# A change to a kernel

A Trainium2 kernel in Tile for eight cores. Each change is traced through the code before it is run; then its result is given, and at the end why.

## The inputs

From the reference program:

~~~python
kernel_name = 'mk_vit_tower_postln_d1_tok_img1024_r4_1ee1a2'
~~~

The reference program's inputs, by name, type and shape, before any split over the cores:

~~~text
x: bfloat16 [64, 3, 96, 96]
L0_tok_W: bfloat16 [256, 768]
L0_tok_b: bfloat16 [256]
L0_tok_cls_token: bfloat16 [1, 1, 256]
L0_tok_pos_enc: bfloat16 [1, 37, 256]
L0_attn_W_in: bfloat16 [1024, 256]
L0_attn_conv_w: bfloat16 [512, 1, 4]
L0_attn_conv_b: bfloat16 [512]
L0_attn_W_x: bfloat16 [33, 512]
L0_attn_W_dt: bfloat16 [512, 1]
L0_attn_b_dt: bfloat16 [512]
L0_attn_A_log: bfloat16 [512, 16]
L0_attn_D_param: bfloat16 [512]
L0_attn_W_out: bfloat16 [256, 512]
L0_ffn_gate_w: bfloat16 [32, 256]
L0_ffn_expert_gate: bfloat16 [32, 128, 256]
L0_ffn_expert_up: bfloat16 [32, 128, 256]
L0_ffn_expert_down: bfloat16 [32, 256, 128]
L0_ffn_shared_gate_w: bfloat16 [128, 256]
L0_ffn_shared_up_w: bfloat16 [128, 256]
L0_ffn_shared_down_w: bfloat16 [256, 128]
~~~

## The kernel

This version passes the check below.

~~~python
import concourse.bass as bass
import concourse.tile as tile
from concourse import mybir
F32 = mybir.dt.float32
F32R = mybir.dt.float32r
BF = mybir.dt.bfloat16
AF = mybir.ActivationFunctionType
OP = mybir.AluOpType
AX = mybir.AxisListType
NB, T = 8, 37
NT = NB * T
D, DI, S = 256, 512, 16
E, I = 32, 128
GROUPS = [(0, 4), (4, 8)]
NG = 4 * T
UNITS = [(0, 3), (3, 3), (6, 2), (8, 3), (11, 3), (14, 2)]
def input_shard_spec():
    return {"x": (("core_a", "core_b", "hbm"), None, None, None)}
def kernel(tc, ins, outs):
    nc = tc.nc
    ins = {k: v[tuple(slice(None) for _ in v.shape)] for k, v in ins.items()}
    out = outs[0][:, :, :]
    P = 128
    ctx = []
    def pool(**kw):
        cm = tc.tile_pool(**kw)
        p = cm.__enter__()
        ctx.append(cm)
        return p
    cst = pool(name="cst", bufs=1)
    drp = pool(name="drp", bufs=1, space=bass.MemoryType.DRAM)
    ps = pool(name="ps", bufs=2, space=bass.MemoryType.PSUM)
    psd = pool(name="psd", bufs=3, space=bass.MemoryType.PSUM)
    psy = pool(name="psy", bufs=2, space=bass.MemoryType.PSUM)
    psa = pool(name="psa", bufs=1, space=bass.MemoryType.PSUM)
    dap = pool(name="dap", bufs=1)
    fs = pool(name="fs", bufs=1)
    frc = tc.tile_pool(name="fr", bufs=1)
    fr = frc.__enter__()
    tags = {id(ps): "mm", id(psd): "dbu", id(psy): "y", id(psa): "acc"}
    rot = {"cyc": [ps, psd, psy, psd, ps, psd, psy, psa], "i": 0}
    def psum(shape, dt=F32, p=None):
        if p is None:
            p = rot["cyc"][rot["i"] % len(rot["cyc"])]
            rot["i"] += 1
        full = [128, 512] if dt == F32 else [128, 1024]
        tag = tags[id(p)]
        t = p.tile(full, dt, tag=tag, name=tag)
        n = 1
        for k in shape[1:]:
            n *= k
        v = t[0:shape[0], 0:n]
        if len(shape) == 3:
            v = v.rearrange("p (a b) -> p a b", b=shape[2])
        elif len(shape) == 4:
            v = v.rearrange("p (a b c) -> p a b c", b=shape[2], c=shape[3])
        return v
    mm = nc.tensor.matmul
    man = tc.manual_schedule()
    man.__enter__()
    x = ins["x"]
    idf = cst.tile([P, P], F32, name="idf")
    nc.vector.memset(idf[:], 0.0)
    nc.gpsimd.affine_select(out=idf[:], in_=idf[:], compare_op=OP.not_equal, fill=1.0, base=0,
                            pattern=[[-1, P]], channel_multiplier=1)
    xs = fr.tile([96, 3, 8, 96], BF, name="xs")
    for c in range(3):
        nc.sync.dma_start(out=xs[:, c].rearrange("p i w -> p (i w)"),
                          in_=x[:, c].rearrange("b (r i) w -> b r (i w)", i=8))
    cvr = fr.tile([P, 4, 4], BF, name="cvr")
    alog = fr.tile([P, 4, 16], BF, name="alog")
    wxs = fr.tile([33, 512], BF, name="wxs")
    sm = [fr.tile([P, 4], BF, name="sm%d" % j) for j in range(4)]
    def vec(n):
        a = ins[n]
        return a.rearrange("(k p) o -> p (k o)", p=P) if len(a.shape) == 2 else a.rearrange("(k p) -> p k", p=P)
    posb = fr.tile([97, 256], BF, name="posb")
    nc.vector.memset(posb[:], 0.0)
    with nc.allow_non_contiguous_dma("small per-channel vectors"):
        nc.scalar.dma_start(out=alog[:], in_=ins["L0_attn_A_log"].rearrange("(k p) s -> p k s", p=P))
        nc.gpsimd.dma_start(out=cvr[:], in_=ins["L0_attn_conv_w"].rearrange("(k p) o c -> p k (o c)", p=P))
        nc.gpsimd.dma_start(out=posb[0:37, :], in_=ins["L0_tok_pos_enc"][0])
        nc.gpsimd.dma_start(out=posb[64:65, :], in_=ins["L0_tok_b"].unsqueeze(0))
        nc.gpsimd.dma_start(out=posb[96:97, :], in_=ins["L0_tok_cls_token"][0])
        nc.gpsimd.dma_start(out=wxs[:], in_=ins["L0_attn_W_x"][:, :])
        nc.gpsimd.dma_start(out=sm[0][:], in_=vec("L0_attn_conv_b"))
        nc.gpsimd.dma_start(out=sm[1][:], in_=vec("L0_attn_W_dt"))
        nc.gpsimd.dma_start(out=sm[2][:], in_=vec("L0_attn_b_dt"))
        nc.gpsimd.dma_start(out=sm[3][:], in_=vec("L0_attn_D_param"))
    tokWT = fr.tile([P, 6, 256], BF, name="tokWT")
    winT = fr.tile([P, 2, 1024], BF, name="winT")
    woT = cst.tile([P, 4, 256], BF, name="woT")
    gwT = cst.tile([P, 2, 32], BF, name="gwT")
    nc.sync.dma_start_transpose(out=tokWT[:], in_=ins["L0_tok_W"][:, :])
    nc.sync.dma_start_transpose(out=winT[:], in_=ins["L0_attn_W_in"][:, :])
    nc.sync.dma_start_transpose(out=woT[:], in_=ins["L0_attn_W_out"][:, :])
    nc.sync.dma_start_transpose(out=gwT[:], in_=ins["L0_ffn_gate_w"][:, :])
    wgT = cst.tile([P, 2, 33, 128], BF, name="wgT")
    wuT = cst.tile([P, 2, 33, 128], BF, name="wuT")
    wdT = cst.tile([P, 33, 256], BF, name="wdT")
    EC = 4
    wjobs = []
    for e0 in range(0, E, EC):
        for w, n in ((wgT, "L0_ffn_expert_gate"), (wuT, "L0_ffn_expert_up")):
            wjobs.append((w[:, :, e0:e0 + EC, :].rearrange("p k e i -> p k (e i)"),
                          ins[n][e0:e0 + EC].rearrange("e i d -> (e i) d")))
        wjobs.append((wdT[:, e0:e0 + EC, :].rearrange("p e d -> p (e d)").unsqueeze(1),
                      ins["L0_ffn_expert_down"][e0:e0 + EC].rearrange("e d i -> (e d) i")))
    wjobs.append((wgT[:, :, 32, :], ins["L0_ffn_shared_gate_w"][:, :]))
    wjobs.append((wuT[:, :, 32, :], ins["L0_ffn_shared_up_w"][:, :]))
    wjobs.append((wdT[:, 32:33, :], ins["L0_ffn_shared_down_w"][:, :]))
    def wload(k):
        for _ in range(k):
            o_, i_ = wjobs.pop(0)
            nc.sync.dma_start_transpose(out=o_, in_=i_)
    wload(8)
    nhalf = cst.tile([P, 2], F32, name="nhalf")
    nc.gpsimd.memset(nhalf[:], -0.5)
    zb = fr.tile([P, 512], BF, name="zb")
    nc.vector.memset(zb[:], 0.0)
    pwm = psum([P, 512], F32, psa)
    def warm(n, cols=512):
        for _ in range(n):
            mm(pwm[:, 0:cols], lhsT=zb[:, 0:P], rhs=zb[:, 0:cols], start=True, stop=True, skip_group_check=True)
    warm(7)
    idb = cst.tile([P, P], BF, name="idb")
    nc.vector.tensor_copy(idb[:], idf[:])
    xdh = fr.tile([P, 4, 8, 40], BF, name="xdh")
    xdl = fr.tile([P, 4, 8, 40], BF, name="xdl")
    for t_ in (xdh, xdl):
        nc.vector.memset(t_[:].rearrange("p a b t -> p (a b) t")[:, :, 0:3], 0.0)
    oh = fr.tile([97, 8, 37], BF, name="oh")
    nc.vector.memset(oh[:], 0.0)
    nc.vector.tensor_copy(oh[0:37], idb[0:37, 0:37].unsqueeze(1).to_broadcast([37, 8, 37]))
    nc.vector.memset(oh[64:65, :, 1:37], 1.0)
    nc.vector.memset(oh[96:97, :, 0:1], 1.0)
    wxBC = fr.tile([P, 4, P], BF, name="wxBC")
    nc.vector.memset(wxBC[:], 0.0)
    A = cst.tile([P, 4, 16], F32, name="A")
    nc.scalar.activation(A[:], alog[:], AF.Exp)
    dmy = fr.tile([P, 2], F32, name="dmy")
    dA0 = [dap.tile([P, 1, 8, NG], F32, tag="dS", name="dS", bufs=2) for _ in range(2)]
    dAJ = {(dt, hf): dap.tile([P, 2, 8, NG], F32, tag="dJ", name="dJ", bufs=4) for dt in (1, 2) for hf in range(2)}
    for t_ in dA0 + list(dAJ.values()):
        nc.gpsimd.memset(t_[:].rearrange("p g s n -> p (g s n)").rearrange("p (x t) -> p x t", t=T)[:, :, 0:1], 0.0)
    maskT = fs.tile([111, 37, 16], BF, name="maskT")
    nc.gpsimd.memset(maskT[:], 0.0)
    for k in range(3):
        nc.gpsimd.affine_select(out=maskT[:], in_=maskT[:], compare_op=OP.not_equal, fill=1.0, base=-37 * k,
                                pattern=[[-1, 37], [0, 16]], channel_multiplier=1)
    xT = fr.tile([P, 6, 48, 6], BF, name="xT")
    xr = fr.tile([96, 3, 6, 8, 16], BF, name="xr")
    cv = fr.tile([P, 4, 4], F32, name="cv")
    dconv = fr.tile([P, 16, P], BF, name="dconv")
    for c in range(3):
        nc.vector.tensor_copy(xr[:, c], xs[:, c].rearrange("p i (n j) -> p n i j", j=16))
    nc.vector.tensor_copy(cv[:], cvr[:])
    for c in range(3):
        pt = psum([P, 6, 96], BF)
        for nw in range(6):
            nc.tensor.transpose(pt[:, nw, :], xr[:, c, nw].rearrange("p i j -> p (i j)"), idb[0:96, 0:96])
        src = pt.rearrange("p n (m q) -> p q m n", q=2)
        nc.scalar.copy(xT[:, 2 * c], src[:, 0])
        nc.vector.tensor_copy(xT[:, 2 * c + 1], src[:, 1])
    nc.scalar.activation(dmy[:], idf[:, 0:2], AF.Silu)
    h0h = cst.tile([P, 2, NT], BF, name="h0h")
    h0l = cst.tile([P, 2, NT], BF, name="h0l")
    for k in range(0, 8):
        nc.vector.tensor_scalar(dconv[:, k, :], idb[:], cv[:, k // 4, k % 4:k % 4 + 1], None, op0=OP.mult)
    for m in range(2):
        ph = psum([P, 8, 37])
        mm(ph, lhsT=posb[:, m * 128:(m + 1) * 128], rhs=oh[:], start=True, stop=False)
        for f in range(6):
            mm(ph[:, :, 1:37], lhsT=tokWT[:, f, m * 128:(m + 1) * 128],
               rhs=xT[:, f].rearrange("p (b h) w -> p b (h w)", b=8), start=False, stop=(f == 5))
        phf = ph.rearrange("p b t -> p (b t)")
        nc.scalar.copy(h0h[:, m], phf)
        nc.vector.tensor_tensor(h0l[:, m], phf, h0h[:, m], op=OP.subtract)
    warm(2)
    for k in range(8, 16):
        nc.vector.tensor_scalar(dconv[:, k, :], idb[:], cv[:, k // 4, k % 4:k % 4 + 1], None, op0=OP.mult)
    def inproj(ms, pools=(None,) * 4):
        pf = [psum([P, 8, 37], F32, pools[i]) for i in range(len(ms))]
        for i_, hh in enumerate((h0h, h0l)):
            for k in range(2):
                for p_, m in zip(pf, ms):
                    mm(p_.rearrange("p b t -> p (b t)"), lhsT=winT[:, k, m * 128:(m + 1) * 128], rhs=hh[:, k],
                       start=(i_ == 0 and k == 0), stop=(i_ == 1 and k == 1))
        return pf
    u = fs.tile([P, 4, NT], F32, name="u")
    uh = cst.tile([P, 4, NT], BF, name="uh")
    ul = cst.tile([P, 4, NT], BF, name="ul")
    smf = cst.tile([P, 4, 4], F32, name="smf")
    pwx = psum([P, 4, 34], BF)
    for k in range(4):
        nc.tensor.transpose(pwx[:, k, 0:33], wxs[:, k * 128:(k + 1) * 128], idb[0:33, 0:33])
    wxT = fr.tile([P, 4, P], BF, name="wxT")
    pxs = inproj([0, 1]) + inproj([2, 3])
    for dt in range(4):
        nc.scalar.copy(xdh[:, dt, :, 3:40], pxs[dt])
        nc.vector.tensor_tensor(xdl[:, dt, :, 3:40], pxs[dt], xdh[:, dt, :, 3:40], op=OP.subtract)
    nc.vector.tensor_copy(wxT[:], pwx[:, :, 0:1].to_broadcast([P, 4, P]))
    nc.vector.tensor_copy(wxBC[:, :, 0:16], pwx[:, :, 1:17])
    nc.vector.tensor_copy(wxBC[:, :, 32:48], pwx[:, :, 17:33])
    for j in range(4):
        nc.gpsimd.tensor_copy(smf[:, :, j], sm[j][:])
    nc.gpsimd.tensor_scalar(A[:], A[:], -1.0, None, op0=OP.mult)
    pBC = psum([P, NT], F32, psa)
    pdt = psum([P, NT], F32, psy)
    def conv(dt):
        pc = psum([P, 8, 37], F32, (psd, ps)[dt % 2])
        n = 0
        for xx in (xdh, xdl):
            for k in range(4):
                mm(pc, lhsT=dconv[:, dt * 4 + k, :], rhs=xx[:, dt, :, k:k + 37], start=(n == 0), stop=(n == 7))
                n += 1
        nc.scalar.activation(u[:, dt], pc.rearrange("p b t -> p (b t)"), AF.Silu, bias=smf[:, dt, 0:1])
        nc.vector.tensor_copy(uh[:, dt], u[:, dt])
        nc.vector.tensor_tensor(ul[:, dt], u[:, dt], uh[:, dt], op=OP.subtract)
    def xproj(k):
        for i_, uu in enumerate((uh, ul)):
            mm(pBC, lhsT=wxBC[:, k], rhs=uu[:, k], start=(i_ == 0 and k == 0), stop=(i_ == 1 and k == 3))
            mm(pdt, lhsT=wxT[:, k], rhs=uu[:, k], start=(i_ == 0 and k == 0), stop=(i_ == 1 and k == 3))
    conv(0)
    conv(1)
    conv(2)
    xproj(0)
    conv(3)
    xproj(1)
    xproj(2)
    xproj(3)
    nc.scalar.activation(dmy[:], idf[:, 0:2], AF.Softplus)
    CS = fr.tile([48, NT], F32, name="CS")
    BS = fr.tile([16, 8, 3, 37], BF, name="BS")
    pB = pBC[0:16, :].rearrange("p (b t) -> p b t", b=8)
    nc.scalar.copy(CS[32:48, :], pBC[32:48, :])
    nc.vector.tensor_copy(BS[:, :, 0, :], pB)
    nc.vector.tensor_tensor(BS[:, :, 2, :], pB, BS[:, :, 0, :], op=OP.subtract)
    nc.vector.tensor_copy(BS[:, :, 1, :], BS[:, :, 0, :])
    cdr = drp.tile([16, NT], F32, name="cdr")
    nc.sync.dma_start(out=cdr[:, :], in_=CS[32:48, :])
    Cb = cst.tile([P, 16, NT], F32, name="Cb")
    for s0, s1 in ((0, 2), (2, 6), (6, 11), (11, 16)):
        nc.sync.dma_start(out=Cb[:, s0:s1].rearrange("p s n -> p (s n)"),
                          in_=cdr[s0:s1, :].rearrange("s n -> (s n)").partition_broadcast(P))
    wload(len(wjobs))
    delta = cst.tile([P, 4, NT], F32, name="delta")
    for dt in range(4):
        nc.scalar.activation(delta[:, dt], pdt, AF.Softplus, bias=smf[:, dt, 2:3], scale=smf[:, dt, 1:2])
    pBT = psum([111, 8, 16], BF, ps)
    for b in range(8):
        nc.tensor.transpose(pBT[:, b, :], BS[:, b].rearrange("p k t -> p (k t)"), idb[0:16, 0:16])
    BT = fs.tile([111, 8, 16], BF, name="BT")
    bd = cst.tile([111, 8, 37, 16], BF, name="bd")
    def mkbd(eng, b):
        eng.tensor_tensor(bd[:, b], maskT[:], BT[:, b].unsqueeze(1).to_broadcast([111, 37, 16]), op=OP.mult)
    duSs = {}
    duT = cst.tile([111, 4, 8, P], BF, name="duT")
    def du_split(dt, e1, e2, e3):
        du = fs.tile([P, NT], F32, tag="du", name="du", bufs=1)
        d3 = du[:].rearrange("p (b t) -> p b t", b=8)
        duS = duSs[dt] = fs.tile([P, 8, 3, 37], BF, tag="duS", name="duS", bufs=1)
        e1.tensor_tensor(du[:], delta[:, dt], u[:, dt], op=OP.mult)
        e1.tensor_copy(duS[:, :, 0, :], d3)
        e2.tensor_tensor(duS[:, :, 1, :], d3, duS[:, :, 0, :], op=OP.subtract)
        e3.tensor_copy(duS[:, :, 2, :], duS[:, :, 0, :])
    def du_tr(dt, p=None, eng=None):
        pT = psum([111, 8, 128], BF, p)
        for b in range(8):
            nc.tensor.transpose(pT[:, b, :], duSs[dt][:, b].rearrange("p k t -> p (k t)"), idb[:])
        if eng is nc.scalar:
            nc.scalar.copy(duT[:, dt], pT)
        else:
            nc.vector.tensor_copy(duT[:, dt], pT)
    dD = cst.tile([P, 4, P], BF, name="dD")
    for dt in range(4):
        nc.gpsimd.tensor_scalar(dD[:, dt, :], idb[:], smf[:, dt, 3:4], None, op0=OP.mult)
    nc.vector.tensor_copy(BT[:], pBT)
    mkbd(nc.gpsimd, 2)
    mkbd(nc.gpsimd, 3)
    du_split(0, nc.vector, nc.vector, nc.vector)
    mkbd(nc.vector, 0)
    du_tr(0, psd)
    mkbd(nc.vector, 1)
    du_split(1, nc.vector, nc.vector, nc.vector)
    pzs = inproj([4, 5], (ps, ps)) + inproj([6, 7], (psy, psa))
    rot["cyc"] = [ps]
    def expg(dt, hf, g=None):
        d4 = delta[:, dt].rearrange("p (g b t) -> p g b t", g=2, t=T)[:, :, :, 1:37]
        t_ = dA0[hf] if dt == 0 else dAJ[dt, hf]
        v = t_[:].rearrange("p g s (b t) -> p g s b t", t=T)
        for s in range(8):
            sc_ = A[:, dt, hf * 8 + s:hf * 8 + s + 1]
            if dt == 0:
                nc.scalar.activation(v[:, 0, s, :, 1:37], d4[:, g], AF.Exp, scale=sc_)
            else:
                nc.scalar.activation(v[:, :, s, :, 1:37], d4, AF.Exp, scale=sc_)
    def dAv(g, dt, s0, ns):
        hf, so = divmod(s0, 8)
        t_ = dA0[hf][:, 0] if dt == 0 else dAJ[dt, hf][:, g]
        return t_[:, so:so + ns].rearrange("p s n -> p (s n)")
    sz = cst.tile([P, 4, NT], F32, name="sz")
    for hf in range(2):
        expg(0, hf, 0)
        for dt in (2 * hf, 2 * hf + 1):
            nc.scalar.activation(sz[:, dt], pzs[dt].rearrange("p b t -> p (b t)"), AF.Tanh, scale=0.5)
    for dt in (1, 2):
        expg(dt, 0)
        expg(dt, 1)
    yzs = {}
    for g, (b0, b1) in enumerate(GROUPS):
        n = (b1 - b0) * T
        yzs[g] = (cst.tile([P, 4, n], BF, name="yh%d" % g), cst.tile([P, 4, n], BF, name="yl%d" % g))
    units = []
    for g, (b0, b1) in enumerate(GROUPS):
        units += [(g, dt, s0, ns) for dt in range(4) for s0, ns in UNITS]
    N0 = sum(1 for u_ in units if u_[0] == 0)
    N = len(units)
    def scan_all(hooks):
        pds, hcs, pys, pend = {}, {}, {}, []
        def dbu(i):
            g, dt, s0, ns = units[i]
            b0, b1 = GROUPS[g]
            nb = b1 - b0
            pd = psum([P, ns, nb, T], F32, psd)
            for b in range(nb):
                mm(pd[:, :, b, :], lhsT=duT[:, dt, b0 + b], rhs=bd[:, b0 + b, :, s0:s0 + ns].rearrange("p t s -> p s t"),
                   start=True, stop=True)
            pds[i] = pd
        def fold(eng, i):
            hc, k = hcs[i]
            eng.tensor_tensor(hc[:, 0:k // 2], hc[:, 0:k // 2], hc[:, k // 2:k], op=OP.add)
            hcs[i] = (hc, k // 2)
        def ysum(i):
            g, dt, s0, ns = units[i]
            b0, b1 = GROUPS[g]
            n = (b1 - b0) * T
            if s0 == 0:
                py = pys[g, dt] = psum([P, n], F32, psy)
                for i_, uu in enumerate((uh, ul)):
                    mm(py, lhsT=dD[:, dt], rhs=uu[:, dt, b0 * T:b1 * T], start=(i_ == 0), stop=False)
            py = pys[g, dt]
            hc, k = hcs.pop(i)
            last = s0 + ns == S
            for s in range(k):
                mm(py, lhsT=idf[:], rhs=hc[:, s], start=False, stop=(last and s == k - 1))
            if last:
                def fin_():
                    yh, yl = yzs[g]
                    yz = wk.tile([P, n], F32, tag="yz", name="yz", bufs=1)
                    nc.vector.scalar_tensor_tensor(yz[:], py, 0.5, sz[:, dt, b0 * T:b1 * T], op0=OP.mult, op1=OP.mult)
                    nc.vector.tensor_copy(yh[:, dt], yz[:])
                    nc.vector.tensor_tensor(yl[:, dt], yz[:], yh[:, dt], op=OP.subtract)
                pend.append(fin_)
        LAG = 2
        dbu(0)
        dbu(1)
        for i in range(N + LAG + 1):
            if i + 2 < N:
                dbu(i + 2)
            if i < N:
                g, dt, s0, ns = units[i]
                b0, b1 = GROUPS[g]
                n = (b1 - b0) * T
                h = wk.tile([P, 444], F32, tag="h", name="h", bufs=3)
                nc.vector.tensor_tensor_scan(
                    h[:, 0:ns * n], dAv(g, dt, s0, ns),
                    pds.pop(i).rearrange("p s b t -> p (s b t)"), 0.0, op0=OP.mult, op1=OP.add)
                hcf = wk.tile([P, 444], F32, tag="hc", name="hc", bufs=3)
                hc = hcf[:, 0:ns * n].rearrange("p (s n) -> p s n", n=n)
                nc.gpsimd.tensor_tensor(hc, h[:, 0:ns * n].rearrange("p (s n) -> p s n", n=n),
                                        Cb[:, s0:s0 + ns, b0 * T:b1 * T], op=OP.mult)
                hcs[i] = (hc, ns)
            while pend:
                pend.pop(0)()
            if 0 <= i - LAG < N:
                ysum(i - LAG)
            for f in hooks.get(i, ()):
                f()
            yield
    frc.__exit__(None, None, None)
    dap2 = pool(name="dap2", bufs=1, reuse_waits="tile")
    wk = pool(name="wk", bufs=2, reuse_waits="tile")
    for hf in range(2):
        dAJ[3, hf] = t_ = dap2.tile([P, 2, 8, NG], F32, tag="dJ", name="dJ", bufs=2)
        nc.gpsimd.memset(t_[:].rearrange("p g s n -> p (g s n)").rearrange("p (x t) -> p x t", t=T)[:, :, 0:1], 0.0)
    expg(3, 0)
    expg(3, 1)
    def mksz(dt):
        nc.vector.scalar_tensor_tensor(sz[:, dt], sz[:, dt], 1.0, pzs[dt].rearrange("p b t -> p (b t)"),
                                       op0=OP.add, op1=OP.mult)
    def step(gen, k=1):
        for _ in range(k):
            if next(gen, "end") == "end":
                return False
        return True
    V, G = nc.vector, nc.gpsimd
    hooks = {
        1: [lambda: mksz(0), lambda: mksz(1)],
        2: [lambda: du_tr(1, ps)],
        3: [lambda: mksz(2), lambda: mksz(3)],
        6: [lambda: du_split(2, V, V, V)],
        7: [lambda: expg(0, 0, 1), lambda: expg(0, 1, 1)],
        8: [lambda: du_tr(2, ps)],
        9: [lambda: mkbd(G, 4)],
        11: [lambda: du_split(3, V, V, V)],
        13: [lambda: du_tr(3, ps), lambda: mkbd(G, 5)],
        15: [lambda: step(p0)],
        16: [lambda: mkbd(G, 6)],
        19: [lambda: mkbd(G, 7)],
        20: [lambda: step(p0)],
        46: [lambda: step(p1)],
        47: [lambda: step(p1)],
    }
    st, hbl, hbl2, accs, ogs = {}, {}, {}, {}, {}
    def post(g, prot):
        b0, b1 = GROUPS[g]
        n = (b1 - b0) * T
        npair = (b1 - b0) // 2
        yh, yl = yzs[g]
        save = None
        h1 = wk.tile([74, npair, 256], F32, tag="h1", name="h1", bufs=1)
        hb = wk.tile([P, 2, n], BF, tag="hb%d" % g, name="hb", bufs=1)
        hl = wk.tile([P, 2, n], BF, tag="hl%d" % g, name="hl", bufs=1)
        hbl[g] = (hb, hl)
        mv = wk.tile([74, npair, 2], F32, tag="mv", name="mv", bufs=1)
        rs = wk.tile([74, npair], F32, tag="rs", name="rs", bufs=1)
        pA, pB_ = prot
        po2 = psum([74, npair, 256], F32, pA)
        pos = [po2[:, pr] for pr in range(npair)]
        def W(pr, ks):
            c0 = b0 * T + pr * 74
            po = pos[pr]
            if 0 in ks:
                for k in range(2):
                    for hh in (h0h, h0l):
                        mm(po[:, k * 128:(k + 1) * 128], lhsT=hh[:, k, c0:c0 + 74], rhs=idb[:],
                           start=(pr != 1 and k == 0 and hh is h0h), stop=False, skip_group_check=True)
            for k in ks:
                for yy in (yh, yl):
                    mm(po, lhsT=yy[:, k, pr * 74:(pr + 1) * 74], rhs=woT[:, k], start=False,
                       stop=(k == 3 and yy is yl), skip_group_check=True)
        for pr in range(npair):
            W(pr, (0, 1))
        yield
        for pr in range(npair):
            W(pr, (2,))
        yield
        for pr in range(npair):
            W(pr, (3,))
        pts = psum([P, npair, 2, 74], F32, pB_)
        yield
        for pr in range(npair):
            bs = wk.tile([74, 6], F32, tag="bs", name="bs")
            nc.vector.bn_stats(bs[:], pos[pr])
            nc.vector.bn_aggr(mv[:, pr], bs[:])
        nc.vector.tensor_scalar(mv[:, :, 1], mv[:, :, 1], 1e-5, None, op0=OP.add)
        nc.vector.tensor_scalar(mv[:, :, 0], mv[:, :, 0], -1.0, None, op0=OP.mult)
        yield
        nc.gpsimd.tensor_tensor(rs[:], mv[:, :, 1], nhalf[0:74, 0:1].to_broadcast([74, npair]), op=OP.pow)
        nc.gpsimd.tensor_tensor(mv[:, :, 0], mv[:, :, 0], rs[:], op=OP.mult)
        yield
        for pr in range(npair):
            nc.scalar.activation(h1[:, pr], pos[pr], AF.Identity, bias=mv[:, pr, 0:1], scale=rs[:, pr:pr + 1])
        yield
        for pr in range(npair):
            for k in range(2):
                nc.tensor.transpose(pts[:, pr, k, :], h1[:, pr, k * 128:(k + 1) * 128], idf[0:74, 0:74])
        yield
        hv = [t_[:].rearrange("p k (r t) -> p r k t", r=npair) for t_ in (hb, hl)]
        nc.scalar.copy(hv[0], pts)
        nc.vector.tensor_tensor(hv[1], pts, hv[0], op=OP.subtract)
        hbl2[g] = True
        yield
        pl = psum([74, npair, 32], F32, pB_)
        for pr in range(npair):
            sl = slice(pr * 74, (pr + 1) * 74)
            for k in range(2):
                for i_, hh in enumerate((hb, hl)):
                    mm(pl[:, pr], lhsT=hh[:, k, sl], rhs=gwT[:, k], start=(k == 0 and i_ == 0), stop=(k == 1 and i_ == 1))
        yield
        lg = wk.tile([74, npair, 32], F32, tag="lg", name="lg", bufs=1)
        sc = wk.tile([74, npair, 32], F32, tag="sc", name="sc", bufs=1)
        nc.vector.tensor_scalar(lg[:], pl, 1e-30, None, op0=OP.add)
        nc.scalar.activation(sc[:], lg[:], AF.Silu)
        rl = wk.tile([74, npair, 32], F32, tag="rl", name="rl", bufs=1)
        nc.vector.reciprocal(rl[:], lg[:])
        yield
        nc.vector.tensor_tensor(sc[:], sc[:], rl[:], op=OP.mult)
        gs = wk.tile([74, npair, 8], F32, tag="gs", name="gs", bufs=1)
        nc.vector.tensor_reduce(gs[:], sc[:].rearrange("p r (g e) -> p r g e", e=4), axis=AX.X, op=OP.add)
        g8 = wk.tile([74, npair, 8], F32, tag="g8", name="g8", bufs=1)
        gm = wk.tile([74, npair, 8], F32, tag="gm", name="gm", bufs=1)
        for pr in range(npair):
            nc.vector.max(g8[:, pr], gs[:, pr])
        yield
        nc.vector.tensor_tensor(gm[:], gs[:], g8[:, :, 3:4].to_broadcast([74, npair, 8]), op=OP.is_ge)
        ms = wk.tile([74, npair, 32], F32, tag="ms", name="ms", bufs=1)
        nc.vector.tensor_tensor(ms[:].rearrange("p r (g e) -> p r g e", e=4), sc[:].rearrange("p r (g e) -> p r g e", e=4),
                                gm[:].unsqueeze(3).to_broadcast([74, npair, 8, 4]), op=OP.mult)
        t8 = wk.tile([74, npair, 8], F32, tag="t8", name="t8", bufs=1)
        rp = wk.tile([74, npair, 32], F32, tag="rp", name="rp", bufs=1)
        for pr in range(npair):
            nc.vector.max(t8[:, pr], ms[:, pr])
        yield
        sw = wk.tile([74, npair], F32, tag="sw", name="sw", bufs=1)
        nc.vector.tensor_reduce(sw[:], t8[:], axis=AX.X, op=OP.add)
        for pr in range(npair):
            nc.vector.match_replace(rp[:, pr], t8[:, pr], ms[:, pr], 0.0)
        nc.vector.tensor_scalar(sw[:], sw[:], 1e-12, None, op0=OP.max)
        nc.vector.tensor_tensor(ms[:], ms[:], rp[:], op=OP.subtract)
        nc.vector.reciprocal(sw[:], sw[:])
        yield
        cb = wk.tile([74, npair, 32], BF, tag="cb", name="cb", bufs=1)
        nc.vector.tensor_tensor(cb[:], ms[:], sw[:].unsqueeze(2).to_broadcast([74, npair, 32]), op=OP.mult)
        pcT = psum([32, npair, 74], BF, pB_)
        for pr in range(npair):
            nc.tensor.transpose(pcT[:, pr, :], cb[:, pr], idb[0:74, 0:74])
        yield
        cT = wk.tile([32, n], BF, tag="cT", name="cT", bufs=1)
        nc.vector.tensor_copy(cT[:], pcT.rearrange("p r t -> p (r t)"))
        cdw = drp.tile([32, n], BF, name="cdw%d" % g)
        nc.sync.dma_start(out=cdw[:, :], in_=cT[:])
        wbt = dap.tile([P, 32, n], BF, tag="dJ", name="wbt%d" % g, bufs=4)
        for e0 in range(0, 32, 8):
            nc.sync.dma_start(
                out=wbt[:, e0:e0 + 8].rearrange("p e n -> p (e n)"),
                in_=cdw[e0:e0 + 8, :].rearrange("e n -> (e n)").partition_broadcast(P))
        st[g] = (hb, hl, wbt)
        yield
    def moe_units(g):
        b0, b1 = GROUPS[g]
        n = (b1 - b0) * T
        step = 512 // n
        hb, hl = hbl[g]
        def nextp():
            c_ = mcyc["pools"]
            mcyc["i"] += 1
            return c_[mcyc["i"] % len(c_)]
        acc = None
        order = [32] + list(range(32))
        units = [order[i:i + step] for i in range(0, 33, step)]
        hus = {}
        def gu(i):
            es = units[i]
            ne = len(es)
            pg = psum([P, ne, n], F32, nextp())
            pu = psum([P, ne, n], F32, nextp())
            for w, pp in ((wgT, pg), (wuT, pu)):
                for i_, e in enumerate(es):
                    for k in range(2):
                        mm(pp[:, i_], lhsT=w[:, k, e], rhs=hb[:, k], start=(k == 0), stop=(k == 1))
            sg = wk.tile([P, step, n], BF, tag="sg", name="sg", bufs=2)
            nc.scalar.activation(sg[:, 0:ne], pg, AF.Silu)
            if i < 10:
                if i == 0:
                    hus["t"] = dap.tile([P, 10, step, n], BF, tag="dJ", name="hu%d" % g, bufs=4)
                hu = hus["t"][:, i]
            else:
                hu = wk.tile([P, step, n], BF, tag="hu", name="hu", bufs=1)[:]
            nc.vector.tensor_tensor(hu[:, 0:ne], pu, sg[:, 0:ne], op=OP.mult)
            hus[i] = hu
        def down(i):
            es = units[i]
            ne = len(es)
            hu = hus.pop(i)
            wbt = st[g][2]
            o = 1 if es[0] == 32 else 0
            nc.vector.tensor_tensor(hu[:, o:ne], hu[:, o:ne], wbt[:, es[o]:es[o] + ne - o], op=OP.mult)
            yield
            for i_, e in enumerate(es):
                for m in range(2):
                    mm(acc[:, m], lhsT=wdT[:, e, m * 128:(m + 1) * 128], rhs=hu[:, i_], start=False,
                       stop=(i == len(units) - 1), skip_group_check=True)
        for i in range(len(units)):
            gu(i)
            yield
        gd[g] = True
        acc = psum([P, 2, n], F32, psa)
        for m in range(2):
            mm(acc[:, m], lhsT=idb[:], rhs=hb[:, m], start=(m == 0), stop=False, skip_group_check=True)
            mm(acc[:, m], lhsT=idb[:], rhs=hl[:, m], start=False, stop=False, skip_group_check=True)
        d = [down(i) for i in range(len(units))]
        next(d[0])
        next(d[1])
        for i in range(len(units)):
            if i + 2 < len(units):
                next(d[i + 2])
            next(d[i], None)
            yield
        accs[g] = acc
    def final(g):
        b0, b1 = GROUPS[g]
        n = (b1 - b0) * T
        npair = (b1 - b0) // 2
        acc = accs[g]
        ao = wk.tile([P, 2, n], F32, tag="ao", name="ao", bufs=1)
        nc.scalar.copy(ao[:, 0], acc[:, 0])
        nc.vector.tensor_copy(ao[:, 1], acc[:, 1])
        yield
        og = wk.tile([74, npair, 256], BF, tag="og%d" % g, name="og", bufs=1)
        mv = wk.tile([74, npair, 2], F32, tag="mv2", name="mv2", bufs=1)
        rs = wk.tile([74, npair], F32, tag="rs2", name="rs2", bufs=1)
        pt2 = psum([74, npair, 256], F32, psy)
        pt = [pt2[:, pr] for pr in range(npair)]
        for pr in range(npair):
            for k in range(2):
                nc.tensor.transpose(pt[pr][:, k * 128:(k + 1) * 128], ao[:, k, pr * 74:(pr + 1) * 74], idf[:])
        yield
        for pr in range(npair):
            bs = wk.tile([74, 6], F32, tag="bs", name="bs")
            nc.vector.bn_stats(bs[:], pt[pr])
            nc.vector.bn_aggr(mv[:, pr], bs[:])
        nc.vector.tensor_scalar(mv[:, :, 1], mv[:, :, 1], 1e-5, None, op0=OP.add)
        nc.gpsimd.tensor_tensor(rs[:], mv[:, :, 1], nhalf[0:74, 0:1].to_broadcast([74, npair]), op=OP.pow)
        yield
        for pr in range(npair):
            nc.vector.tensor_scalar(og[:, pr], pt[pr], mv[:, pr, 0:1], rs[:, pr:pr + 1], op0=OP.subtract, op1=OP.mult)
        yield
        ogs[g] = og
    mcyc = {"pools": [ps], "i": 0}
    gd = {}
    p0, p1 = post(0, (psa, ps)), post(1, (psy, psy))
    m0, m1 = moe_units(0), moe_units(1)
    for i, _ in enumerate(scan_all(hooks)):
        if i >= N0 + 2:
            step(p0)
        if i >= N0 + 12 and i % 2 and 0 in hbl2:
            step(m0)
    mcyc["pools"] = [ps, psd, psd, ps, psd]
    while True:
        a = step(p0)
        b = step(m0)
        c = step(p1)
        d = step(m1) if (1 in hbl2 and 0 in accs) else False
        if not (a or b or c):
            break
    ov = out.rearrange("(r b2 bb) t d -> b2 (bb t) r d", r=8, bb=2)
    ev = [dap2.tile([74, 2, 8, 256], BF, tag="dJ", name="ev%d" % i, bufs=2) for i in range(2)]
    with tc.collective(replica_groups=[list(range(8))], shared_outs=[e[:] for e in ev], sems=2) as cc:
        incs = [0, 0]
        def send(g):
            for pr in range(2):
                incs[g] += cc.remote_dma_broadcast_einops(ev[g][:, pr], ogs[g][:, pr], remote_sem=cc.sems[g],
                                                          repeat="R p f -> S p R f")
        f0 = final(0)
        while step(f0):
            step(m1)
        send(0)
        while step(m1):
            pass
        for _ in final(1):
            pass
        send(1)
        for g in range(2):
            cc.wait_inc(cc.sems[g], incs[g], acquire=[ev[g][:]])
            for pr in range(2):
                (nc.sync, nc.scalar)[pr].dma_start(out=ov[2 * g + pr], in_=ev[g][:, pr])
    man.__exit__(None, None, None)
    for cm in reversed(ctx):
        cm.__exit__(None, None, None)
~~~

## The check

Each version is built for the chip and then run in the instruction-level simulator with its race detector on. The run must end, and the outputs must be finite and agree with the reference within bounds. A version can fail by a data race, a semaphore race, a deadlock, NaN or inf, wrong values, a read of memory that it has not written, or a refusal by the build. The simulator fills memory that was never written with NaN and refuses most reads of bytes that still belong to an earlier tile. Tile gives a tile its slot at its first write; tiles of one tag take their slots in the order in which the code first writes them, while other ready work may be reordered; a deadlock over slots is found when the kernel is built. The race detector takes semaphore waits and drains, with what follows from them, as order. Queue order serves between TensorE's matmuls and transposes, except in the row-tile case below; on another engine it does not order a compute instruction's write after an earlier compute instruction's read, whatever the distance. It also counts as data races, when nothing orders them, two engines on one PSUM bank and 32-partition quadrant, reads included; two matmuls from different row tiles of one tiling mode into one bank and quadrant; and two Pool instructions in which different Q7 cores both read or both write the same 16 partitions, the cores being counted from each operand's start partition. A wait on an engine's compute instruction covers its earlier compute instructions. Most reads of SBUF or PSUM bytes last written under another tensor's name are refused, padding included.

## Change 1, to the kernel above

~~~diff
--- before.py
+++ after.py
@@ -229,6 +229,7 @@
     xproj(1)
     xproj(2)
     xproj(3)
+    pzs = inproj([4, 5], (ps, ps))
     nc.scalar.activation(dmy[:], idf[:, 0:2], AF.Softplus)
     CS = fr.tile([48, NT], F32, name="CS")
     BS = fr.tile([16, 8, 3, 37], BF, name="BS")
@@ -247,9 +248,10 @@
     delta = cst.tile([P, 4, NT], F32, name="delta")
     for dt in range(4):
         nc.scalar.activation(delta[:, dt], pdt, AF.Softplus, bias=smf[:, dt, 2:3], scale=smf[:, dt, 1:2])
-    pBT = psum([111, 8, 16], BF, ps)
+    pBT = psum([111, 8, 16], BF, psd)
     for b in range(8):
         nc.tensor.transpose(pBT[:, b, :], BS[:, b].rearrange("p k t -> p (k t)"), idb[0:16, 0:16])
+    pzs += inproj([6, 7], (psy, psa))
     BT = fs.tile([111, 8, 16], BF, name="BT")
     bd = cst.tile([111, 8, 37, 16], BF, name="bd")
     def mkbd(eng, b):
@@ -276,14 +278,13 @@
     for dt in range(4):
         nc.gpsimd.tensor_scalar(dD[:, dt, :], idb[:], smf[:, dt, 3:4], None, op0=OP.mult)
     nc.vector.tensor_copy(BT[:], pBT)
-    mkbd(nc.gpsimd, 2)
     mkbd(nc.gpsimd, 3)
     du_split(0, nc.vector, nc.vector, nc.vector)
     mkbd(nc.vector, 0)
     du_tr(0, psd)
     mkbd(nc.vector, 1)
+    mkbd(nc.vector, 2)
     du_split(1, nc.vector, nc.vector, nc.vector)
-    pzs = inproj([4, 5], (ps, ps)) + inproj([6, 7], (psy, psa))
     rot["cyc"] = [ps]
     def expg(dt, hf, g=None):
         d4 = delta[:, dt].rearrange("p (g b t) -> p g b t", g=2, t=T)[:, :, :, 1:37]
@@ -291,8 +292,8 @@
         v = t_[:].rearrange("p g s (b t) -> p g s b t", t=T)
         for s in range(8):
             sc_ = A[:, dt, hf * 8 + s:hf * 8 + s + 1]
-            if dt == 0:
-                nc.scalar.activation(v[:, 0, s, :, 1:37], d4[:, g], AF.Exp, scale=sc_)
+            if g is not None:
+                nc.scalar.activation(v[:, 0 if dt == 0 else g, s, :, 1:37], d4[:, g], AF.Exp, scale=sc_)
             else:
                 nc.scalar.activation(v[:, :, s, :, 1:37], d4, AF.Exp, scale=sc_)
     def dAv(g, dt, s0, ns):
@@ -329,8 +330,8 @@
             pds[i] = pd
         def fold(eng, i):
             hc, k = hcs[i]
-            eng.tensor_tensor(hc[:, 0:k // 2], hc[:, 0:k // 2], hc[:, k // 2:k], op=OP.add)
-            hcs[i] = (hc, k // 2)
+            eng.tensor_tensor(hc[:, 0], hc[:, 0], hc[:, k - 1], op=OP.add)
+            hcs[i] = (hc, k - 1)
         def ysum(i):
             g, dt, s0, ns = units[i]
             b0, b1 = GROUPS[g]
@@ -352,7 +353,7 @@
                     nc.vector.tensor_copy(yh[:, dt], yz[:])
                     nc.vector.tensor_tensor(yl[:, dt], yz[:], yh[:, dt], op=OP.subtract)
                 pend.append(fin_)
-        LAG = 2
+        LAG = 3
         dbu(0)
         dbu(1)
         for i in range(N + LAG + 1):
@@ -366,11 +367,13 @@
                 nc.vector.tensor_tensor_scan(
                     h[:, 0:ns * n], dAv(g, dt, s0, ns),
                     pds.pop(i).rearrange("p s b t -> p (s b t)"), 0.0, op0=OP.mult, op1=OP.add)
-                hcf = wk.tile([P, 444], F32, tag="hc", name="hc", bufs=3)
+                hcf = wk.tile([P, 444], F32, tag="hc", name="hc", bufs=4)
                 hc = hcf[:, 0:ns * n].rearrange("p (s n) -> p s n", n=n)
                 nc.gpsimd.tensor_tensor(hc, h[:, 0:ns * n].rearrange("p (s n) -> p s n", n=n),
                                         Cb[:, s0:s0 + ns, b0 * T:b1 * T], op=OP.mult)
                 hcs[i] = (hc, ns)
+                if g == 1 and ns == 3:
+                    fold(nc.gpsimd, i)
             while pend:
                 pend.pop(0)()
             if 0 <= i - LAG < N:
@@ -384,8 +387,8 @@
     for hf in range(2):
         dAJ[3, hf] = t_ = dap2.tile([P, 2, 8, NG], F32, tag="dJ", name="dJ", bufs=2)
         nc.gpsimd.memset(t_[:].rearrange("p g s n -> p (g s n)").rearrange("p (x t) -> p x t", t=T)[:, :, 0:1], 0.0)
-    expg(3, 0)
-    expg(3, 1)
+    expg(3, 0, 0)
+    expg(3, 1, 0)
     def mksz(dt):
         nc.vector.scalar_tensor_tensor(sz[:, dt], sz[:, dt], 1.0, pzs[dt].rearrange("p b t -> p (b t)"),
                                        op0=OP.add, op1=OP.mult)
@@ -400,17 +403,18 @@
         2: [lambda: du_tr(1, ps)],
         3: [lambda: mksz(2), lambda: mksz(3)],
         6: [lambda: du_split(2, V, V, V)],
-        7: [lambda: expg(0, 0, 1), lambda: expg(0, 1, 1)],
+        7: [lambda: expg(0, 0, 1), lambda: expg(0, 1, 1), lambda: expg(3, 0, 1), lambda: expg(3, 1, 1)],
         8: [lambda: du_tr(2, ps)],
-        9: [lambda: mkbd(G, 4)],
+        9: [lambda: mkbd(V, 4)],
+        10: [lambda: mkbd(V, 5)],
         11: [lambda: du_split(3, V, V, V)],
-        13: [lambda: du_tr(3, ps), lambda: mkbd(G, 5)],
+        13: [lambda: du_tr(3, ps)],
         15: [lambda: step(p0)],
-        16: [lambda: mkbd(G, 6)],
-        19: [lambda: mkbd(G, 7)],
-        20: [lambda: step(p0)],
-        46: [lambda: step(p1)],
+        16: [lambda: mkbd(V, 6)],
+        19: [lambda: mkbd(V, 7)],
+        22: [lambda: step(p0)],
         47: [lambda: step(p1)],
+        48: [lambda: step(p1)],
     }
     st, hbl, hbl2, accs, ogs = {}, {}, {}, {}, {}
     def post(g, prot):
@@ -419,7 +423,7 @@
         npair = (b1 - b0) // 2
         yh, yl = yzs[g]
         save = None
-        h1 = wk.tile([74, npair, 256], F32, tag="h1", name="h1", bufs=1)
+        h1 = wk.tile([P, npair, 256], F32, tag="h1", name="h1", bufs=1)[0:74]
         hb = wk.tile([P, 2, n], BF, tag="hb%d" % g, name="hb", bufs=1)
         hl = wk.tile([P, 2, n], BF, tag="hl%d" % g, name="hl", bufs=1)
         hbl[g] = (hb, hl)
@@ -499,7 +503,7 @@
         nc.vector.tensor_tensor(ms[:].rearrange("p r (g e) -> p r g e", e=4), sc[:].rearrange("p r (g e) -> p r g e", e=4),
                                 gm[:].unsqueeze(3).to_broadcast([74, npair, 8, 4]), op=OP.mult)
         t8 = wk.tile([74, npair, 8], F32, tag="t8", name="t8", bufs=1)
-        rp = wk.tile([74, npair, 32], F32, tag="rp", name="rp", bufs=1)
+        rp = wk.tile([74, npair, 32], F32, tag="rl", name="rp", bufs=1)
         for pr in range(npair):
             nc.vector.max(t8[:, pr], ms[:, pr])
         yield
@@ -558,6 +562,7 @@
                 hu = hus["t"][:, i]
             else:
                 hu = wk.tile([P, step, n], BF, tag="hu", name="hu", bufs=1)[:]
+            yield
             nc.vector.tensor_tensor(hu[:, 0:ne], pu, sg[:, 0:ne], op=OP.mult)
             hus[i] = hu
         def down(i):
@@ -573,7 +578,7 @@
                     mm(acc[:, m], lhsT=wdT[:, e, m * 128:(m + 1) * 128], rhs=hu[:, i_], start=False,
                        stop=(i == len(units) - 1), skip_group_check=True)
         for i in range(len(units)):
-            gu(i)
+            yield from gu(i)
             yield
         gd[g] = True
         acc = psum([P, 2, n], F32, psa)
@@ -594,7 +599,7 @@
         n = (b1 - b0) * T
         npair = (b1 - b0) // 2
         acc = accs[g]
-        ao = wk.tile([P, 2, n], F32, tag="ao", name="ao", bufs=1)
+        ao = wk.tile([P, 2, 256], F32, tag="h1", name="ao", bufs=1)[:, :, 0:n]
         nc.scalar.copy(ao[:, 0], acc[:, 0])
         nc.vector.tensor_copy(ao[:, 1], acc[:, 1])
         yield
@@ -623,16 +628,19 @@
     p0, p1 = post(0, (psa, ps)), post(1, (psy, psy))
     m0, m1 = moe_units(0), moe_units(1)
     for i, _ in enumerate(scan_all(hooks)):
-        if i >= N0 + 2:
+        if i >= N0 + 3:
             step(p0)
-        if i >= N0 + 12 and i % 2 and 0 in hbl2:
+        if i >= N0 + 9 and 0 in hbl2:
             step(m0)
     mcyc["pools"] = [ps, psd, psd, ps, psd]
+    n1 = 0
     while True:
         a = step(p0)
-        b = step(m0)
+        b = step(m0, 2)
         c = step(p1)
-        d = step(m1) if (1 in hbl2 and 0 in accs) else False
+        if 1 in hbl2 and 0 in gd and n1 < 14:
+            step(m1)
+            n1 += 1
         if not (a or b or c):
             break
     ov = out.rearrange("(r b2 bb) t d -> b2 (bb t) r d", r=8, bb=2)
~~~

### Trace

1. Hunks in order.
 - `pzs = inproj([4, 5], (ps, ps))` moves up behind `xproj(3)`: both slots of ps.
 - pBT goes to psd; `pzs += inproj([6, 7], (psy, psa))` follows it.
 - mkbd 2 goes to Vector; the old pzs line goes away.
 - expg takes a group for any dt.
 - fold adds plane k-1 into plane 0.
 - LAG 2 to 3; tag hc 3 to 4 slots; group 1 units of ns 3 fold on Pool.
 - dAJ[3] is filled for group 0 first, for group 1 at hook 7.
 - Hooks: mkbd 4..7 on Vector at 9, 10, 16, 19; p0 at 15 and 22; p1 at 47 and 48.
 - h1 becomes [128, 2, 256] cut to 74 rows; ao takes tag h1; rp takes tag rl.
 - gu becomes a generator with a yield before the hu product.
 - Driver: p0 from 27, m0 from 33 every trip, m0 two steps per trip later, m1 capped at 14 steps.

2. PSUM for the early pzs. conv runs psd, ps, psd, ps, so the ps tiles before pzs[0], pzs[1] are those of conv(1), conv(3), read by the Silu written earlier. Does anything need ps before they are freed? pBT moved to psd and du_tr(0) uses psd. The next ps user is du_tr(1) at hook 2, after `mksz(0)` and `mksz(1)` at hook 1. For psy, pdt holds one slot and pzs[2] the other. For psa, pzs[3] waits for the CS and BS copies of pBC, written earlier. winT is in fr, still open. `pzs` is a list of four in the old order. Closed.

3. The first py with LAG 3. ysum(0) runs at i=3, before hook 3 frees pzs[2]. It needs one psy slot, and the oldest tile, pdt, was read out by the Softplus lines. The second py is unit 6 at i=9. Closed by pdt's last read.

4. bd and duT. mkbd(b) for 0..3 precede dbu(0). Group 1 is first read by dbu(24), written at i=22; the last block, 7, is written at hook 19. Sources maskT and BT sit in fs, which stays open. Every operand is SBUF on Vector. Closed.

5. expg. For dt 0 the index is `0 if dt == 0`, matching the one-group tile; for dt 3 it is g. `d4[:, g]` is the same group. dA0 is overwritten at hook 7, after scans 0..5. dAJ[3] group 0 is ready for unit 18, group 1 for unit 42. The t=0 columns still come from the memset. dt 1 and 2 pass no g and take the old branch. Closed.

6. The fold. With ns=3: plane 0 += plane 2, then (hc, 2). ysum multiplies planes 0 and 1 into py, so the total over s is kept. The units that end a dt have ns=2 (s0=14), are not folded, and reach `last and s == k - 1` with k=2. The fold is a Pool product followed by a Pool add on the same partitions from start 0, so each Q7 core meets only its own 16 rows. Is the read after write ordered? Both instructions name the same tracked tile, and Tile draws that edge. hc slots: hc(4) is written at i=4, ysum(0) reads at i=3; four slots suffice. Closed.

7. LAG against post. Group 0 dt 1 ends at unit 11: ysum at 14, fin_ at 15 before hook 15, so W(0,1) has its yh. dt 2 ends at 17: fin_ at 21, hook 22. dt 3 ends at 23: ysum 26, fin_ 27, third p0 step at 27 after the scan's yield. Group 1: dt 1 fin_ at 39, dt 2 fin_ at 45, hooks 47 and 48. The range is 52 trips, so unit 47 has ysum at 50 and fin_ at 51; W(3) of p1 follows. psy for p1: po2 at 47 takes the slot of py for dt 2, finished at 45; pts takes that of dt 3, finished at 51. Closed.

8. ps while p0 and m0 overlap. p0: pts at 27, hb copies at 32 (hbl2 set), pl at 33, lg at 34, pcT at 38, cT at 39. At 33 m0 asks for pg and pu: pg takes pts's slot, pu needs pl's, whose reader lg is written at 34. Is that a slot cycle? lg needs only pl's matmuls, ahead on TensorE, and the new yield puts hu(0) after lg on Vector. No wait returns to pu, and scan 34 uses a pd already issued at 32. Later, unit 3 starts at 39 after the cT copy of pcT. Each further pg, pu follows written readers. Whether build ordering could still refuse a slot freed by a later-written line is left open here; the data dependences have no cycle.

9. dJ slots. hu0 is first written at 34 and takes dAJ[1,0], last scanned at units 30..32. wbt0 at 39 takes dAJ[1,1], last scanned at 35. hu1 and wbt1 take dAJ[2,*], finished by unit 41. Sizes 8880 and 9472 bytes fit 9472. Closed.

10. The driver. m0 has 22 gu steps, 19 of them in 33..51. m1 starts after gd[0], so tags sg and ps/psd are never wanted by both gu streams. Fourteen m1 steps are units 0..6; the one-slot tag hu (unit 10) and acc of m1 are reached only in the f0 loop, after m0 has finished. There `step(f0)` writes the ao copies that free psa before m1 reaches its acc. `down` of m1 needs st[1], set when p1 is done. `step(m0, 2)` returns False only on exhaustion, with accs[0] set. Closed.

11. Shared tags. Write order of h1: h1(0), h1(1), ao(0), ao(1); ao comes after p1 is exhausted. ao writes and reads only columns 0:148, h1 all 256 of 74 rows. rl(0), rp(0) are both written by i=37, p1's later; rl's last read (`sc * rl`) precedes rp. Closed.

12. Space is near the limit, so in bytes per partition, padded to 32: cst 112928, dap 47360, fs 9152, dap2 27136, wk 24320 (h 5376, hc 7168, h1 2048, hb/hl 2432, sg and hu 2688, og 2048, yz 608, the rest 1952). Sum 220896? Correction in the next step.

13. dap2 is 18944 for dJ alone; the ev tiles share that tag, so 8192 does not add. The sum is 112928 + 47360 + 9152 + 18944 + 24320 = 212704. The Trainium skill gives about 208 KiB usable. It fits with about 130 bytes left. The fourth hc slot (+1792) is paid for mostly by ao (-1184) and rp (-256). fr is closed before wk opens.

14. Weighing. No missing writer, wrong index or unordered pair was found. The riskiest new access is pu(0) at i=33 into the bank of pl; the lg read, which depends on nothing from pu, releases it. The next risk is the margin of about 130 bytes. The forecast is a pass.

Verdict before the run: it passes the check (chance of passing: 82 in 100).

### Result

The version passed the check.

## Why change 1 passed

A near version read memory that it had not written, or went out of bounds:

~~~text
concourse.bass_interp.WorkerFailure: Worker process crashed during simulation: 1 (exit code 1), 2 (exit code 1), 3 (exit code 1), 4 (exit code 1), 5 (exit code 1), 6 (exit code 1), 7 (exit code 1), 8 (exit code 1)
Worker 1 raised RuntimeError: Attempt to read data for sbuf tensor yh0_563 (id: 63) accessed memory that's uninitialized
(The other workers' errors are in this exception's `raised`, and on stderr.)
~~~

From that version to this one:

~~~diff
--- before.py
+++ after.py
@@ -413,7 +413,7 @@
         16: [lambda: mkbd(V, 6)],
         19: [lambda: mkbd(V, 7)],
-        20: [lambda: step(p0)],
-        46: [lambda: step(p1)],
+        22: [lambda: step(p0)],
         47: [lambda: step(p1)],
+        48: [lambda: step(p1)],
     }
     st, hbl, hbl2, accs, ogs = {}, {}, {}, {}, {}
~~~

The change lengthens the pipeline with `LAG = 3`. Within a trip the order is: `pend` is drained, then `ysum(i - LAG)` runs, then the hooks. `fin_`, which writes `yh[:, dt]`, therefore runs one trip after the `ysum` that queues it.

Group 0's dt 2 ends at unit 17. Its `ysum` now runs at i=20 and its `fin_` at i=21. The second `step(p0)` is `W(pr, (2,))`, which reads `yy[:, 2, ...]` as lhsT. With `22: [lambda: step(p0)]` that read is written after the write.

The near version kept `20: [lambda: step(p0)]`. There the hook ran on the trip that only queued `fin_`, so the matmul was written before any write of that plane. Its message, a read of uninitialized `yh0_563`, fits exactly this; plane 2 is likely, since the message names no index.

In the kernel before the change, `LAG = 2` put `fin_` at i=20, ahead of the hooks of that trip. The rule comes from the code order plus the message: Tile takes dependences in written order and cannot attach a read to a write that comes later.

Group 1 had room either way: dt 1 and dt 2 finish at i=39 and i=45, before 46 and 47. That half alone was not run.

On a chip. No chip run of this version is shown, and a pass in the simulator leaves that open.

The trace in hindsight. The forecast was right. Step 7 decided it: "dt 2 ends at 17: fin_ at 21, hook 22" is the exact distance that the near version lacked. The recount holds: 24 units per group, N=48, 52 trips, third `step(p0)` at 27 with that trip's `fin_` before it.

Step 12's "dap2 27136" counted `ev` as extra; it shares tag `dJ`, so 18944, as step 13 corrected, giving 212704 and about 130 bytes left. Step 10 is wrong in two details, though its conclusion holds. In the `while True` loop `m1` starts on trip 6, and `step(p1)` is exhausted on trip 14, so the loop breaks after nine `m1` steps and the cap of 14 is never reached. The `f0` loop adds only four more, so unit 10 and the `acc` of `m1` are reached not there but in the later `while step(m1)` loop, still after the `ao` copies of `f0` and after `m0` has finished. The other steps stand.

Step 8 left one doubt on the builder's slot order; the passing build settles it for this version. Step 14 called the `pu` bank the riskiest access; the only run of a near version broke at `yh` instead.

To carry over. When a software pipeline's lag grows, recompute for each hook placed at a fixed trip number the trip at which its operand's writer is issued, including any deferred list drained earlier in the loop body than the hooks.
